# A change to a kernel

A Trainium2 kernel in raw Bass. Each change is traced through the code before it is run; then its result is given, and at the end why.

## The inputs

From the reference program:

~~~python
kernel_name = 'mk_gnn_ffn_d2_gnn_r32_44c3b0'
~~~

The reference program's inputs, by name, type and shape:

~~~text
x: float32 [3125, 256]
src: int32 [53125]
dst: int32 [53125]
edge_attr_64: float32 [53125, 64]
L0_gnn_Wq: float32 [256, 256]
L0_gnn_Wk: float32 [256, 256]
L0_gnn_Wv: float32 [256, 256]
L0_gnn_We: float32 [64, 8]
L0_gnn_Wo: float32 [256, 256]
L0_gnn_bo: float32 [256]
L0_ffn_W1: float32 [256, 1024]
L0_ffn_b1: float32 [1024]
L0_ffn_Wg: float32 [1024, 8]
L0_ffn_bg: float32 [8]
L0_ffn_Wd: float32 [8, 1024, 256]
L0_ffn_bd: float32 [8, 256]
L1_gnn_W1: float32 [256, 256]
L1_gnn_W2: float32 [256, 256]
L1_gnn_b: float32 [256]
L1_ffn_Wr: float32 [256, 8]
L1_ffn_br: float32 [8]
L1_ffn_ln_g: float32 [8, 256]
L1_ffn_ln_b: float32 [8, 256]
L1_ffn_W1: float32 [8, 256, 1024]
L1_ffn_b1: float32 [8, 1024]
L1_ffn_W2: float32 [8, 1024, 256]
L1_ffn_b2: float32 [8, 256]
~~~

## The kernel

This version passes the check below. Parts that the changes do not touch are left out, as marked.

~~~python
from contextlib import ExitStack
import concourse.bass as bass
from concourse import mybir
F32 = mybir.dt.float32
BF16 = mybir.dt.bfloat16
I32 = mybir.dt.int32
ALU = mybir.AluOpType
ACT = mybir.ActivationFunctionType
AX = mybir.AxisListType
N_NODES, D = 3125, 256
N_EDGES, ED = 53125, 64
H, DH = 8, 32
X, C = 8, 1024
P = 125
T = N_NODES // P
G = 5
NG = T // G
# ... lines 18 to 29 left out
R = 42
# ... lines 31 to 33 left out
KD, KC = D // 128, C // 128
S = 128
NB0 = (N_NODES + X * (S - 1)) // S
# ... lines 37 to 39 left out
LN_EPS = 1e-5
# ... lines 41 to 43 left out
class Order:
    def __init__(self, sem):
        self.sem, self.n, self.base = sem, 0, 0
    def link(self, eng, ins):
        ins.then_inc(self.sem, 1)
        self.n += 1
        eng.wait_ge(self.sem, self.base + self.n)
    def turn(self, i, per):
        self.base, self.start, self.per = i * per, self.n, per
# ... lines 53 to 55 left out
def build(nc, x, src, dst, edge_attr_64, L0_gnn_Wq, L0_gnn_Wk, L0_gnn_Wv, L0_gnn_We, L0_gnn_Wo, L0_gnn_bo,
# ... lines 57 to 59 left out
    def sb(ctx, name, shape, dt=F32):
        return ctx.enter_context(nc.sbuf_tensor(name, shape, dt))
    def sb_high(ctx, name, shape, dt=F32):
        return ctx.enter_context(nc.sbuf_tensor(name, shape, dt, side="right"))
    def ps(ctx, name, shape, dt=F32):
        return ctx.enter_context(nc.psum_tensor(name, shape, dt))
    def sem(name):
        return top.enter_context(nc.semaphore(name))
    def dram(name, shape, dt=F32):
        return nc.dram_tensor(name, shape, dt, kind="Internal").ap()
    def rows_of_tiles(a):
        return a.rearrange("(t p) d -> p t d", p=P)
    with top:
        q_rows = dram("q_rows", [N_NODES, D])
        k_rows = dram("k_rows", [KB * R, 3 * D], BF16)
        ranks = dram("ranks", [E * J])
        locals_ = dram("locals_", [(NK + 1) * G * E], BF16)
        bases = dram("bases", [1, NK * BW], I32)
# ... lines 78 to 86 stand in the diff
        n_rows = sb(top, "n_rows", [128, T, D])
        n_sb = n_rows[0:P]
        nT = n_rows[:].rearrange("p t d -> p (t d)")[:, 0:T * KD * P].rearrange("p (n c) -> p n c", c=P)
        ident = sb(top, "ident", [128, 128])
        iota_row = sb(top, "iota_row", [E, P])
        before = sb(top, "before", [E, E])
        ones = sb(top, "ones", [128, 128])
        rank8 = sb(top, "rank8", [P, T, X])
        src_i = sb(top, "src_i", [E, J], I32)
        dst_i = sb(top, "dst_i", [E, J], I32)
        dst_f = sb(top, "dst_f", [E, J])
        same = sb(top, "same", [E, J])
# ... lines 99 to 108 left out
        gate = sb(top, "gate", [P, 2, T])
        from_i = sb(top, "from_i", [S, NB1], I32)
        to_i = sb(top, "to_i", [S, NB1], I32)
        gate_i = sb(top, "gate_i", [S, NB1], I32)
        block_e = sb(top, "block_e", [1, NB1], I32)
        block_w = sb(top, "block_w", [1, NB1], I32)
# ... lines 115 to 119 left out
        tile_n = sb(top, "tile_n", [P, G, D])
        exp_par = sb(top, "exp_par", [128, X, KC + 2 * KD])
        b1_0 = sb(top, "b1_0", [128, KC])
        dve_order = Order(sem("dve_order"))
# ... lines 124 to 128 left out
        def inverse_root(v, y, a, t):
            link = lambda ins: dve_order.link(v, ins)
            link(nc.vector.tensor_scalar(y.bitcast(I32), a.bitcast(I32), 1, None, ALU.logical_shift_right))
            link(nc.vector.tensor_scalar(y.bitcast(I32), y.bitcast(I32), -1.0, float(0x5F3759DF), ALU.mult, ALU.add))
            for _ in range(3):
                link(nc.vector.tensor_tensor(t, y, y, ALU.mult))
                link(nc.vector.scalar_tensor_tensor(t, t, -0.5, a, ALU.mult, ALU.mult))
                link(nc.vector.scalar_tensor_tensor(y, t, 1.5, y, ALU.add, ALU.mult))
# ... lines 137 to 169 left out
        s_xr = [sem0(f"x{n}_loaded") for n in range(1, NG)]
# ... lines 171 to 175 left out
        s_run, s_runpre, s_rank, s_rankst, s_rankd, s_local, s_localst, s_base = (sem0(n) for n in (
# ... lines 177 to 186 left out
        s_got = [sem(f"rows{g}_gathered") for g in range(GQ)]
# ... lines 188 to 221 left out
            below = sb(st, "below", [P, G, J], BF16)
# ... lines 223 to 587 left out
        score = sb(top, "score", [E, H, J])
# ... lines 589 to 689 left out
            def _(pool):
                for n in range(AHEAD, NK):
                    if n >= GQ:
                        pool.wait_ge(s_free, n - GQ + 1)
                    for u in range(G):
                        nc.gpsimd.indirect_dma_start(out=qr[:, n % GQ, u, :], out_offset=None, in_=q_rows,
                                                     in_offset=bass.IndirectOffsetOnAxis(ap=src_t[:, n, u:u + 1], axis=0))\
                          .then_inc(s_got[n % GQ], 16)
                for s in sems0:
                    pool.sem_clear(s)
# ... lines 700 to 882 left out
        x_sb = sb(top, "x_sb", [P, T, D])
        carry_on = sb(top, "carry_on", [E, T, P])
        over = sb(top, "over", [P, T, H])
# ... lines 886 to 899 left out
        with ExitStack() as st:
# ... lines 901 to 907 left out
            first = sb(st, "first", [E, 2, J])
# ... lines 909 to 923 left out
            def _(sp):
# ... lines 925 to 929 left out
                sp.dma_start(next_i[FULL - 1:FULL, :], dst[FULL * J:FULL * J + 1].rearrange("(p j) -> p j", p=1),
                             allow_slow_non_contiguous=True).then_inc(s_next, 16)
                for n in range(4):
                    sp.wait_ge(s_dot[n], 16)
                for a, b in HALVES:
                    sp.dma_start(x_sb[a:b], rows_of_tiles(x)[a:b]).then_inc(s_xback, 16)
                sp.dma_start(bo[:], L0_gnn_bo.partition_broadcast(P)).then_inc(s_xback, 16)
                sp.dma_start(wo[:], L0_gnn_Wo.rearrange("(k p) d -> p k d", p=128)).then_inc(s_w3, 16)
                sp.dma_start(w1[:], L0_ffn_W1.rearrange("(k p) d -> p k d", p=128)).then_inc(s_w3, 16)
# ... lines 939 to 944 left out
            def _(pool):
                nc.gpsimd.iota(carry_on[:], pattern=[[P, T], [1, P]], base=0, channel_multiplier=0,
                               allow_small_or_imprecise_dtypes=True).then_inc(s_targets, 1)
                for s in sems1:
                    pool.sem_clear(s)
                pool.wait_ge(s_sumst, 16)
                for t in range(G):
                    nc.gpsimd.indirect_dma_start(out=den[:, t, :], out_offset=None, in_=expsum_rows,
                                                 in_offset=bass.IndirectOffsetOnAxis(ap=end_i[:, t:t + 1], axis=0))\
                      .then_inc(s_group[0], 16)
            @block.scalar
            def _(act):
                act.dma_start(w_v[:], L0_gnn_Wv.rearrange("(k p) d -> p k d", p=128)).then_inc(s_wv, 16)
                act.sem_inc(s_v0e, 2)
                for t in range(T):
                    act.wait_ge(s_v0, t + 1)
                    nc.scalar.activation(v_sb[:, t, :], psV[0:P, t % 2, 0:D], ACT.Copy).then_inc(s_v0e, 1)
                for h in range(H):
                    act.wait_ge(s_m, h + 1)
                    nc.scalar.activation(fmax[:, h, :], rmax[:, h, :], ACT.Exp).then_inc(s_ex, 1)
# ... lines 965 to 988 left out
            def _(v):
# ... lines 990 to 1011 left out
                nc.vector.tensor_copy(cols[:, LAST, :], dst_f[:, J - 1:J].to_broadcast([E, H])).then_inc(s_rows, 1)
# ... lines 1013 to 1039 left out
                for h in range(H):
                    nc.vector.tensor_tensor(rmax[:, h, :], score[:, h, :], rmax[:, h, :], ALU.subtract).then_inc(s_m, 1)
# ... lines 1042 to 1046 left out
                link(nc.vector.tensor_tensor(x_sb[:], x_sb[:], bo[:].unsqueeze(1).to_broadcast([P, T, D]), ALU.add))
                v.wait_ge(s_over, 1)
                link(nc.vector.tensor_copy(over[:].rearrange("p t h -> p (t h)"), psO[0:P, 0:T * H]))
        for s in sems1:
            nc.release_semaphore(s)
        sems2 = []
# ... lines 1053 to 1072 stand in the diff
            psT = ps(st, "psT3", [128, 3, 512])
# ... lines 1074 to 1092 stand in the diff
                    nc.gpsimd.indirect_dma_start(out=den[:, t, :], out_offset=None, in_=expsum_rows,
                                                 in_offset=bass.IndirectOffsetOnAxis(ap=end_i[:, t:t + 1], axis=0))\
                      .then_inc(s_group[t // G], 16)
            @block.vector
            def _(v):
                def weights(i):
                    tiles = slice(i * G, (i + 1) * G)
                    link = lambda ins: dve_order.link(v, ins)
# ... lines 1101 to 1107 left out
                def weigh(i):
                    tiles = slice(i * G, (i + 1) * G)
                    if i:
                        v.wait_ge(s_trA, i)
                    nc.vector.tensor_tensor(tile_a[:].rearrange("p u (h d) -> p (u h) d", h=H),
                                            v_sb[:, tiles, :].rearrange("p u (h d) -> p (u h) d", h=H),
                                            attn[:, tiles, :].rearrange("p u h -> p (u h)").unsqueeze(2)
                                            .to_broadcast([P, G * H, DH]), ALU.mult).then_inc(s_agg, 1)
                def update(i):
                    tiles = slice(i * G, (i + 1) * G)
                    v.wait_ge(s_o3, i + 1)
                    dve_order.link(v, nc.vector.tensor_tensor(x_sb[:, tiles, :], x_sb[:, tiles, :],
                                                              psO[0:P, :].rearrange("p (u d) -> p u d", d=D)[:, 0:G, :], ALU.add))
                    v.sem_inc(s_res, 1)
                    if i:
# ... lines 1123 to 1129 stand in the diff
                weights(0)
                weigh(0)
                weights(1)
                weigh(1)
                update(0)
                dve_order.link(v, nc.vector.tensor_scalar(degree[:], counts[:, 0, :], 1.0, None, ALU.max))
                inverse_root(v, rsq_deg[:], degree[:], root_t[:, 0:T])
                v.sem_inc(s_root3, 1)
                for i in range(2, NG):
                    weights(i)
                for i in range(1, NG):
# ... lines 1141 to 1147 stand in the diff
                    act.wait_ge(s_trA, i + 1)
                    fetch_turned(tT, psT).then_inc(s_tA, 1)
                def gelus(i):
                    act.wait_ge(s_trB, i + 1)
                    for b in range(3):
                        u, w = 2 * b, min(2, G - 2 * b)
                        last = nc.scalar.activation(nT[:, :, u * P:(u + w) * P].rearrange("x k (u p) -> x u k p", u=w),
                                                    psT[:, b, 0:w * KD * P].rearrange("x (u k p) -> x u k p", u=w, k=KD), ACT.Copy)
                    last.then_inc(s_tB, 1)
                    for n in range(2 * KC):
                        m, f = n // 2, n % 2
                        act.wait_ge(s_h3, i * 2 * KC + n + 1)
                        nc.scalar.activation(hT[:, m, f * HALF[0]:f * HALF[0] + HALF[f]], psH[:, n % 2, 0:HALF[f]], ACT.Gelu,
                                             bias=b1_0[:, m:m + 1]).then_inc(s_ge3, 1)
                def keep_logits(i):
                    for f in range(2):
# ... lines 1164 to 1169 stand in the diff
                    gelus(i)
# ... lines 1171 to 1176 stand in the diff
            def _(pe):
                def turn_aggregate(i):
                    pe.wait_ge(s_agg, i + 1)
                    if i == 1:
                        pe.wait_ge(s_tA, 1)
                    elif i:
                        pe.wait_ge(s_tB, i - 1)
                    turn_tiles(pe, psT, tile_a).then_inc(s_trA, 1)
                def project(i):
# ... lines 1186 to 1191 stand in the diff
                                                    start=(k == 0), stop=(k == KD - 1))
                    last.then_inc(s_o3, 1)
                def turn_normed(i):
                    pe.wait_ge(s_n3, i + 1)
                    pe.wait_ge(s_tA, min(i + 2, NG))
                    turn_tiles(pe, psT, tile_n).then_inc(s_trB, 1)
                def hidden(i):
                    pe.wait_ge(s_tB, i + 1)
                    for n in range(2 * KC):
                        m, f = n // 2, n % 2
                        if n >= 2:
                            pe.wait_ge(s_ge3, i * 2 * KC + n - 1)
                        elif i:
                            pe.wait_ge(s_lg3e, i * 2 + n - 1)
                        for k in range(KD):
                            last = nc.tensor.matmul(psH[:, n % 2, 0:HALF[f]], w1[:, k, m * 128:(m + 1) * 128],
                                                    nT[:, k, f * HALF[0]:f * HALF[0] + HALF[f]],
                                                    start=(k == 0), stop=(k == KD - 1))
                        last.then_inc(s_h3, 1)
                def gate_logits(i):
                    pe.wait_ge(s_ge3, (i + 1) * 2 * KC)
                    for f in range(2):
                        for m in range(KC):
                            at = 32 * (m % 4)
                            last = nc.tensor.matmul(psH[at:at + X, f, 0:HALF[f]], wg[:, m, :],
# ... lines 1217 to 1222 stand in the diff
                        last = nc.tensor.matmul(psT[0:P, 2, D + t * X:D + (t + 1) * X], logitsT[:, t * P:(t + 1) * P], fold[:],
                                                start=True, stop=True)
                    return last
                pe.wait_ge(s_w3, 64)
# ... lines 1227 to 1230 left out
                for i in range(NG):
                    turn_normed(i)
                    if i + 1 < NG:
                        project(i + 1)
                    hidden(i)
                    if i:
                        fold_logits(i - 1)
# ... lines 1238 to 1243 stand in the diff
        def route(name, picks, n_blocks, done, ahead):
            s_pick, s_cum, s_onehot, s_map, s_iota, s_places, s_inblk, s_apart, s_onehot_act = (sem(name + n) for n in (
                "_picked", "_counted", "_one_hots", "_mapped", "_iota", "_places", "_in_blocks", "_slots_apart", "_one_hots_by_act"))
            s_gates, s_gturn, s_gkept, s_gst = (sem(name + n) for n in (
                "_gates_ready", "_gates_turned", "_gates_kept", "_gates_stored"))
            by_act = range(0, T) if picks == 2 else range(16, T)
            by_dve = range(0, by_act.start)
            with ExitStack() as st:
# ... lines 1252 to 1260 left out
                run = sb(st, name + "run", [P, T, X])
# ... lines 1262 to 1291 left out
                psG = ps(st, name + "psG", [128, 512])
                gate_t = sb(st, name + "gate_t", [picks * T, P])
                block = st.enter_context(nc.Block(no_gpsimd_drain=True))
                @block.sync
                def _(sp):
                    if ahead:
                        for i in range(NG):
# ... lines 1299 to 1302 left out
                            for a, b in HALVES:
                                sp.dma_start(rows_of_tiles(tok1)[a:b, i * G:(i + 1) * G, :], n_sb[a:b, i * G:(i + 1) * G, :])\
                                  .then_inc(s_tok[1], 16)
                        for e in range(AHEAD8, X):
# ... lines 1307 to 1315 stand in the diff
                    nc.gpsimd.iota(step[:], pattern=[[0, X], [S, T]], base=0, channel_multiplier=0,
                                   allow_small_or_imprecise_dtypes=True).then_inc(s_iota, 1)
                    nc.gpsimd.iota(b_of[:], pattern=[[1, n_blocks], [0, X]], base=0, channel_multiplier=0,
                                   allow_small_or_imprecise_dtypes=True).then_inc(s_iota, 1)
                    for row, n in ((row_s, S), (row_b, n_blocks)):
                        nc.gpsimd.iota(row[:], pattern=[[1, n]], base=0, channel_multiplier=0,
                                       allow_small_or_imprecise_dtypes=True).then_inc(s_iota, 1)
                    nc.gpsimd.iota(t_num[:], pattern=[[T, picks], [1, T]], base=0, channel_multiplier=0,
                                   allow_small_or_imprecise_dtypes=True).then_inc(s_iota, 1)
                    nc.gpsimd.iota(spare[:], pattern=[[0, n_blocks // 2], [S, 2]], base=N_NODES, channel_multiplier=1,
                                   allow_small_or_imprecise_dtypes=True).then_inc(s_iota, 1)
                    for s in done:
                        pool.sem_clear(s)
                @block.scalar
                def _(act):
# ... lines 1331 to 1338 stand in the diff
                    if picks == 1:
                        name_rows(0)
                    k = picks - 1
                    act.wait_ge(s_places, 1)
# ... lines 1343 to 1349 left out
                    if picks == 2:
                        name_rows(1)
                @block.tensor
                def _(pe):
                    pe.wait_ge(s_pick, 3)
# ... lines 1355 to 1363 stand in the diff
                            pe.wait_ge(s_onehot_act, 2)
                        for t in range(T):
                            last = nc.tensor.matmul(psM[0:S, 0:2 * n_blocks], in_slot[:, k, t, :],
                                                    named[:, k, t].rearrange("p a b -> p (a b)"),
                                                    start=(k == 0 and t == 0), stop=(k == picks - 1 and t == T - 1))
                    last.then_inc(s_map, 1)
                @block.vector
                def _(v):
# ... lines 1372 to 1375 left out
                    if picks == 1:
                        link(nc.vector.tensor_tensor(logits[:], logits[:], gate_b[:].unsqueeze(1).to_broadcast([P, T, X]), ALU.add))
                        link(nc.vector.tensor_reduce(col[:, 0, :], logits[:], AX.X, ALU.max))
                        nc.vector.tensor_tensor(work[:], logits[:], over_e(0), ALU.subtract).then_inc(s_pick, 1)
# ... lines 1380 to 1391 left out
                    v.sem_inc(s_gates, 1)
# ... lines 1393 to 1447 left out
        def experts(name, n_blocks, tok, s_tok, total, s_base, W1, W2, b2, own_w1):
            s_x0 = [sem(f"{name}_rows{n}") for n in range(2)]
            s_w1 = [sem(f"{name}_w1_{n}_loaded") for n in range(2)] if own_w1 else None
            s_w2 = [sem(f"{name}_w2_{n}_loaded") for n in range(2)]
            s_tr, s_xT, s_h, s_ge, s_y, s_ye = (sem(name + n) for n in (
                "_turned", "_xT_ready", "_hidden", "_gelu", "_y_done", "_y_ready"))
            s_yst = [sem(f"{name}_y{n}_stored") for n in range(2)]
            turns = n_blocks // 2
            assert n_blocks == 2 * turns
            with ExitStack() as st:
                w1 = [sb(st, f"{name}w1_{n}", [128, KD, C]) for n in range(2)] if own_w1 else [w1_common]
                w2 = None if own_w1 else [sb(st, f"{name}w2_{n}", [128, KC, D]) for n in range(2)]
                b2r = [sb(st, f"{name}b2_{n}", [S, D]) for n in range(2)]
# ... lines 1461 to 1463 left out
                hT = [sb(st, f"{name}hT_{n}", [128, KC, S]) for n in range(2)]
                yr = [sb(st, f"{name}yr_{n}", [S, D if own_w1 else 2 * D]) for n in range(2)]
                y_own = None if own_w1 else sb(st, f"{name}y_own", [S, D])
                y_stats = None if own_w1 else sb(st, f"{name}y_stats", [S, 6])
                y_mean = None if own_w1 else sb(st, f"{name}y_mean", [S, 2])
                y_root = None if own_w1 else sb(st, f"{name}y_root", [S, 3])
                par = [sb(st, f"{name}par_{n}", [128, KC + 2 * KD]) for n in range(2)]
                psT = ps(st, name + "psT", [128, 2, 512])
                psH = [ps(st, f"{name}psH{n}", [128, C]) for n in range(2)]
                psY = ps(st, name + "psY", [128, 2, 512])
                exp_flat = exp_par[:].rearrange("p e c -> p (e c)")
                npar = KC + 2 * KD
                s_yg, s_gate = sem(name + "_y_weighed"), [sem(f"{name}_gate{n}_loaded") for n in range(2)]
                s_xb = None if own_w1 else [sem(f"{name}_base{n}_loaded") for n in range(2)]
                block = st.enter_context(nc.Block(no_gpsimd_drain=True))
# ... lines 1479 to 1508 left out
                    def load_rows(b):
                        pool.wait_ge(s_tr, b + 1)
                        nc.gpsimd.indirect_dma_start(out=xr[b % 2][:], out_offset=None, in_=tok,
                                                     in_offset=bass.IndirectOffsetOnAxis(ap=from_i[:, b:b + 1], axis=0))\
                          .then_inc(s_x0[b % 2], 16)
# ... lines 1514 to 1517 left out
                    def load_base(b):
                        if b >= 2:
                            pool.wait_ge(s_yst[b % 2], 16 * (b // 2))
                        nc.gpsimd.indirect_dma_start(out=yr[b % 2][:, 0:D + 1], out_offset=None, in_=base0,
                                                     in_offset=bass.IndirectOffsetOnAxis(ap=from_i[:, b:b + 1], axis=0))\
                          .then_inc(s_xb[b % 2], 16)
                    def store_pairs(b):
                        pool.wait_ge(s_yg, b + 1)
                        nc.gpsimd.indirect_dma_start(out=total, out_offset=bass.IndirectOffsetOnAxis(ap=to_i[:, b:b + 1], axis=0),
                                                     in_=yr[b % 2][:], in_offset=None).then_inc(s_yst[b % 2], 16)
# ... lines 1528 to 1557 left out
                def _(act):
                    act.sem_inc(s_ge, 2)
                    with act.Fori(0, turns) as t:
                        for s in range(2):
                            for m in range(KC):
                                if m % (KC // 2) == 0:
                                    act.wait_ge(s_h, (t * 2 + s) * 2 + 5 + m // (KC // 2))
                                last = nc.scalar.activation(hT[s][:, m, :], psH[s][:, m * 128:(m + 1) * 128], ACT.Gelu,
                                                            bias=par[s][:, m:m + 1] if own_w1 else b1_0[:, m:m + 1])
                            last.then_inc(s_ge, 1)
                @block.tensor
                def _(pe):
                    def turn(t, s):
                        pe.wait_ge(s_x0[s], (t + 1) * 16)
                        for k in range(KD):
                            last = nc.tensor.transpose(psT[:, s, k * 128:(k + 1) * 128], xr[s][:, k * 128:(k + 1) * 128], ident[:])
                        last.then_inc(s_tr, 1)
# ... lines 1575 to 1587 left out
                    def experts_of(at):
                        if not own_w1:
                            return (None, None)
                        return nc.values_load_multi_w_load_instructions(
                            block_w[0:1, at], engines=[mybir.EngineType.PE], min_val=0, max_val=(X - 1) * KC,
                            skip_runtime_bounds_check_because="a block's expert is held below the number of experts")[1]
                    def output(t, s, first):
                        b = t * 2 + s
                        if not own_w1:
                            pe.wait_ge(s_w2[s], (t + 1) * 32)
                        pe.wait_ge(s_ge, b + 3)
                        pe.wait_ge(s_ye, b + 1)
                        for m in range(KC):
                            w = w2[s][:, m, :] if first is None else \
                                w2_all[:, bass.ds(first + m, 1), :].rearrange("p a d -> p (a d)")
                            last = nc.tensor.matmul(psY[:, s, 0:D], hT[s][:, m, :], w, start=(m == 0), stop=(m == KC - 1))
                        last.then_inc(s_y, 1)
                    pe.sem_inc(s_tr, 2)
# ... lines 1606 to 1608 left out
                    if not own_w1:
                        pe.wait_ge(s_w1c, 16)
# ... lines 1611 to 1613 left out
                    with pe.Fori(0, turns - 1) as t:
                        first = experts_of(bass.ds(t * 2, 2))
# ... lines 1616 to 1621 left out
                    first = experts_of(slice(n_blocks - 2, n_blocks))
# ... lines 1623 to 1626 left out
                def _(v):
                    def fetch_rows(t, s, order):
# ... lines 1629 to 1634 left out
                        v.wait_ge(s_tr, b + 3)
# ... lines 1636 to 1643 left out
                    def fetch_output(t, s, slot_used=True):
                        b = t * 2 + s
                        if slot_used:
                            v.wait_ge(s_yst[s], t * 16)
# ... lines 1648 to 1651 left out
                        v.wait_ge(s_y, b + 1)
                        v.sem_inc(carrier, 1)
                        dve_order.link(v, nc.vector.tensor_tensor(yr[s][:], psY[:, s, 0:D], b2r[s][:], ALU.add))
                        v.sem_inc(s_ye, 1)
                        v.wait_ge(s_gate[s], (t + 1) * 16)
                        v.sem_inc(carrier, 1)
                        nc.vector.tensor_scalar(yr[s][:], yr[s][:], gate_s[s][:, 0:1], None, ALU.mult).then_inc(s_yg, 1)
                    def finish_rows(t, s):
                        b = t * 2 + s
                        link = lambda ins: dve_order.link(v, ins)
                        rows, mean, var = yr[s][:, 0:D], y_mean[:, 0:1], y_root[:, 0:1]
                        v.wait_ge(s_y, b + 1)
                        v.sem_inc(carrier, 1)
                        link(nc.vector.tensor_tensor(y_own[:], psY[:, s, 0:D], b2r[s][:], ALU.add))
                        v.sem_inc(s_ye, 1)
                        v.wait_ge(s_gate[s], (t + 1) * 16)
                        v.sem_inc(carrier, 1)
                        v.wait_ge(s_xb[s], (t + 1) * 16)
# ... lines 1670 to 1678 left out
                        nc.vector.tensor_scalar(yr[s][:, D:2 * D], rows, mean, y_root[:, 1:2], ALU.subtract, ALU.mult).then_inc(s_yg, 1)
                    v.sem_inc(s_ye, 2)
# ... lines 1681 to 1690 left out
                    with v.Fori(1, turns - 1) as t:
                        dve_order.turn(t - 1, 4 if own_w1 else 2 * FINISH_LINKS)
                        for s in range(2):
                            fetch_rows(t + 1, s, bass.ds(t * 2 + s + 2, 1))
# ... lines 1695 to 1697 left out
                                finish_rows(t, s)
                    dve_order.leave(turns - 2)
                    for s in range(2):
                        if own_w1:
# ... lines 1702 to 1715 stand in the diff
        s_got7 = [sem(f"rows7_{g}_gathered") for g in range(GI)]
        PG = tuple(range(7, NK, 2))
        NP = len(PG)
        AT = 3
# ... lines 1720 to 1723 left out
        s_chunk = [sem(f"f_chunk{n}_loaded") for n in range(AT)]
# ... lines 1725 to 1728 left out
        with ExitStack() as st:
# ... lines 1730 to 1742 left out
            block = st.enter_context(nc.Block(no_gpsimd_drain=True))
# ... lines 1744 to 1752 left out
            def _(pool):
                for n in range(NK):
                    if n >= GI:
                        pool.wait_ge(s_free7, n - GI + 1)
                    for u in range(G):
                        if by_pe(n, u):
                            continue
                        nc.gpsimd.indirect_dma_start(out=fr[:, n % GI, u, :], out_offset=None, in_=f_rows,
                                                     in_offset=bass.IndirectOffsetOnAxis(ap=f_at[:, n * G + u:n * G + u + 1], axis=0))\
                          .then_inc(s_got7[n % GI], 16)
# ... lines 1763 to 1782 left out
            def _(v):
# ... lines 1784 to 1789 left out
                def low_part(m):
                    _, whole, part = piece(m)
                    v.wait_ge(s_mid7, m + 1)
                    nc.vector.tensor_tensor(part[2], whole, part[1], ALU.subtract).then_inc(s_lo7, 1)
                def one_hots(k):
                    v.wait_ge(s_named7, k + 1)
                    nc.vector.tensor_tensor(onehot[:, k % 2], psP[0:P, k % 2, D:D + E].unsqueeze(1).to_broadcast([P, T, E]),
                                            node_f[:].unsqueeze(2).to_broadcast([P, T, E]), ALU.is_equal).then_inc(s_oh7, 1)
# ... lines 1798 to 1810 left out
                nc.vector.tensor_copy(cols7[:], src_i[:, PG[0] * G + G - 1::2 * G]).then_inc(s_cols7, 1)
# ... lines 1812 to 1967 left out
            def _(pool):
                for t in range(T):
                    nc.gpsimd.indirect_dma_start(out=gr_rows[:, t, :], out_offset=None, in_=run_rows,
                                                 in_offset=bass.IndirectOffsetOnAxis(ap=end_i[:, t:t + 1], axis=0))\
                      .then_inc(s_group[t // G], 16)
                pool.wait_ge(s_inv, 1)
                for i in range(OWN_ACT, NG):
                    tiles = slice(i * G, (i + 1) * G)
                    nc.gpsimd.tensor_tensor(n_sb[:, tiles, :], gr[:, tiles, :], inv_own[:, tiles].unsqueeze(2).to_broadcast([P, G, D]),
                                            ALU.mult).then_inc(s_ownv, 1)
                pool.wait_ge(s_ownv, NG - OWN_ACT)
# ... lines 1979 to 2227 left out
            def _(act):
                act.dma_start(out[PARTS11[0][0]:PARTS11[0][1]].rearrange("(n r) d -> n (r d)", r=5),
                              sum1[PARTS11[0][0]:PARTS11[0][1]].rearrange("(n r) d -> n (r d)", r=5)).then_inc(s_out, 16)
            @block.sync
            def _(sp):
                sp.dma_start(out[PARTS11[1][0]:PARTS11[1][1]].rearrange("(n r) d -> n (r d)", r=5),
                             sum1[PARTS11[1][0]:PARTS11[1][1]].rearrange("(n r) d -> n (r d)", r=5)).then_inc(s_out, 16)
                sp.dma_start(out[PARTS11[1][1]:N_NODES], sum1[PARTS11[1][1]:N_NODES]).then_inc(s_out, 16)
                sp.wait_ge(s_out, 48)
# ... lines 2237 to 2254 left out
~~~

## The check

Each version is built for the chip and then run in the instruction-level simulator with its race detector on. The run must end, and the outputs must be finite and agree with the reference within bounds. A version can fail by a data race, a semaphore race, a deadlock, NaN or inf, wrong values, a read of memory that it has not written, or a refusal by the build. The simulator fills memory that was never written with NaN and refuses most reads of bytes that still belong to an earlier tile.

## Change 1, to the kernel above

~~~diff
--- before.py
+++ after.py
@@ -78,9 +78,9 @@
         dot_rows = dram("dot_rows", [H, E * J])
         expsum_rows = dram("expsum_rows", [E * J, H])
         run_rows = dram("run_rows", [E * J, D])
-        tok0 = dram("tok0", [N_NODES, D])
+        hidden0 = dram("hidden0", [N_NODES, C])
         tok1 = dram("tok1", [N_NODES, D])
-        base0 = dram("base0", [N_NODES, D + 1])
+        base0 = dram("base0", [N_NODES, D + 2])
         pair_rows = dram("pair_rows", [N_NODES + 2 * S, 2 * D])
         sum1 = dram("sum1", [N_NODES + 2 * S, D])
         gate_rows = dram("gate_rows", [2 * N_NODES, 1])
@@ -1053,20 +1053,28 @@
         def sem2(name):
             sems2.append(nc.alloc_semaphore(name=name))
             return sems2[-1]
-        s_agg, s_trA, s_tA, s_trB, s_tB, s_o3, s_n3, s_kept3, s_h3, s_ge3, s_lg3, s_lg3e = (sem2(n) for n in (
-            "agg_ready", "agg_turned", "aggT_ready", "n3_turned", "n3T_ready", "o3_done", "n3_ready", "n3_kept",
+        s_agg, s_trA, s_tA, s_trB, s_tB, s_o3, s_n3, s_hturn, s_h3, s_ge3, s_lg3, s_lg3e = (sem2(n) for n in (
+            "agg_ready", "agg_turned", "aggT_ready", "n3_turned", "n3T_ready", "o3_done", "n3_ready", "hidden_turned",
             "h3_done", "gelu3_done", "logits3_done", "logits3_kept"))
         s_lgT, s_res, s_fold = sem2("logits_turned"), sem2("residual_ready"), sem2("fold_made")
-        s_root3 = sem2("degree_roots_ready")
+        s_root3, s_hcv, s_hca = sem2("degree_roots_ready"), sem2("hidden_kept_by_vector"), sem2("hidden_kept_by_scalar")
         s_tok = [sem(f"tokens{n}_stored") for n in range(2)]
         s_base = [sem(f"residual{n}_stored") for n in range(2)]
+        s_w2f = sem("first_w2_loaded")
         HALF = (313, 312)
+        EARLY = 5
+        w2f_ctx = ExitStack()
+        w2_first = sb_high(w2f_ctx, "w2_first", [128, X * KC, D])
+        h_far = sb_high(w2f_ctx, "h_far", [P, G - 3, C])
+        h_near = score[0:P].rearrange("p h j -> p (h j)")[:, 0:3 * C].rearrange("p (u c) -> p u c", c=C)
         with ExitStack() as st:
-            tile_a = sb(st, "tile_a", [P, G, D])
-            tT = sb(st, "tT3", [128, G * KD, P])
-            nT = sb(st, "nT3", [128, KD, G * P])
-            hT = sb(st, "hT3", [128, KC, G * P])
-            logitsT = sb(st, "logitsT", [128, N_NODES])
+            late = w2_first[:, EARLY * KC:, :].rearrange("p k d -> p (k d)")
+            tile_a = late[0:P, 0:G * D].rearrange("p (u d) -> p u d", d=D)
+            tT = late[:, G * D:G * D + G * KD * P].rearrange("p (n c) -> p n c", c=P)
+            logitsT = late[:, G * (D + KD * P):G * (D + KD * P) + N_NODES]
+            n_flat = n_rows[:].rearrange("p t d -> p (t d)")
+            hT = n_flat[:, 0:KC * G * P].rearrange("p (k c) -> p k c", k=KC)
+            nT = n_flat[:, KC * G * P:(KC + KD) * G * P].rearrange("p (k c) -> p k c", k=KD)
             fold = sb(st, "fold", [128, X])
             den2 = sb(st, "den2", [P, G, H])
             degree = sb(st, "degree", [P, T])
@@ -1074,19 +1082,32 @@
             psO = ps(st, "psO3", [128, 3 * 512])
             psH = ps(st, "psH3", [128, 2, 512])
             block = st.enter_context(nc.Block(no_gpsimd_drain=True))
+            def hidden_half(j):
+                u, at = j // 2, j % 2 * 512
+                return (h_near[:, u] if u < 3 else h_far[:, u - 3])[:, at:at + 512]
             @block.sync
             def _(sp):
                 sp.dma_start(sum1[N_NODES:N_NODES + 2 * S], x[0:2 * S]).then_inc(s_base[1], 16)
                 sp.wait_ge(s_root3, 1)
                 sp.dma_start(rows_of_tiles(base0[:, D:D + 1]), rsq_deg[:].unsqueeze(2), allow_slow_non_contiguous=True).then_inc(s_base[0], 16)
-                with sp.Fori(0, NG) as i:
-                    sp.wait_ge(s_kept3, i + 1)
+                def keep_base(i):
+                    sp.wait_ge(s_res, i + 1)
                     for a, b in HALVES:
-                        sp.dma_start(rows_of_tiles(base0[:, 0:D])[a:b, bass.ds(i * G, G), :], x_sb[a:b, bass.ds(i * G, G), :])\
+                        sp.dma_start(rows_of_tiles(base0[:, 0:D])[a:b, i * G:(i + 1) * G, :], x_sb[a:b, i * G:(i + 1) * G, :])\
                           .then_inc(s_base[0], 16)
+                def keep_hidden(i):
+                    sp.wait_ge(s_hcv, (i + 1) * G)
+                    sp.wait_ge(s_hca, (i + 1) * G)
                     for a, b in HALVES:
-                        sp.dma_start(rows_of_tiles(tok0)[a:b, bass.ds(i * G, G), :], n_sb[a:b, bass.ds(i * G, G), :])\
-                          .then_inc(s_tok[0], 16)
+                        sp.dma_start(rows_of_tiles(hidden0)[a:b, i * G:i * G + 3, :], h_near[a:b]).then_inc(s_tok[0], 16)
+                        sp.dma_start(rows_of_tiles(hidden0)[a:b, i * G + 3:(i + 1) * G, :], h_far[a:b]).then_inc(s_tok[0], 16)
+                for e in range(EARLY):
+                    sp.dma_start(w2_first[:, e * KC:(e + 1) * KC, :], L0_ffn_Wd[e].rearrange("(k p) d -> p k d", p=128)).then_inc(s_w2f, 16)
+                keep_base(0)
+                for i in range(1, NG):
+                    keep_base(i)
+                    keep_hidden(i - 1)
+                keep_hidden(NG - 1)
             @block.gpsimd
             def _(pool):
                 for t in range(G, T):
@@ -1123,7 +1144,12 @@
                         v.wait_ge(s_trB, i)
                     dve_order.link(v, normalise(v, lambda u: x_sb[:, i * G + u, :], lambda u: tile_n[:, u, :]))
                     v.sem_inc(s_n3, 1)
-                    nc.vector.tensor_tensor(n_sb[:, tiles, :], tile_n[:], tile_n[:], ALU.max).then_inc(s_kept3, 1)
+                def keep_hidden(i):
+                    if i:
+                        v.wait_ge(s_tok[0], 64 * i)
+                    for j in range(0, 2 * G, 2):
+                        v.wait_ge(s_hturn, i * 2 * G + j + 1)
+                        nc.vector.tensor_copy(hidden_half(j), psO[0:P, j % 3 * 512:(j % 3 + 1) * 512]).then_inc(s_hcv, 1)
                 dve_order.link(v, nc.vector.tensor_tensor(fold[:], ident[:, 0:X], ident[:, 32:32 + X], ALU.add))
                 dve_order.link(v, nc.vector.tensor_tensor(fold[:], fold[:], ident[:, 64:64 + X], ALU.add))
                 nc.vector.tensor_tensor(fold[:], fold[:], ident[:, 96:96 + X], ALU.add).then_inc(s_fold, 1)
@@ -1141,7 +1167,9 @@
                     if i + 1 < NG:
                         weigh(i + 1)
                     update(i)
-                v.wait_ge(s_kept3, NG)
+                    keep_hidden(i - 1)
+                keep_hidden(NG - 1)
+                v.wait_ge(s_hcv, NG * G)
             @block.scalar
             def _(act):
                 def fetch_aggregate(i):
@@ -1164,6 +1192,12 @@
                         act.wait_ge(s_lg3, i * 2 + f + 1)
                         at = i * G * P + f * HALF[0]
                         nc.scalar.activation(logitsT[:, at:at + HALF[f]], psH[:, f, 0:HALF[f]], ACT.Copy).then_inc(s_lg3e, 1)
+                def keep_hidden(i):
+                    if i:
+                        act.wait_ge(s_tok[0], 64 * i)
+                    for j in range(1, 2 * G, 2):
+                        act.wait_ge(s_hturn, i * 2 * G + j + 1)
+                        nc.scalar.activation(hidden_half(j), psO[0:P, j % 3 * 512:(j % 3 + 1) * 512], ACT.Copy).then_inc(s_hca, 1)
                 fetch_aggregate(0)
                 fetch_aggregate(1)
                 for i in range(NG):
@@ -1171,6 +1205,8 @@
                     if i + 2 < NG:
                         fetch_aggregate(i + 2)
                     keep_logits(i)
+                    keep_hidden(i)
+                act.wait_ge(s_hca, NG * G)
                 act.wait_ge(s_lgT, 1)
                 nc.scalar.activation(logits[:].rearrange("p t e -> p (t e)"), psT[0:P, 2, D:D + T * X], ACT.Copy)
             @block.tensor
@@ -1186,6 +1222,9 @@
                     pe.wait_ge(s_tA, i + 1)
                     if i:
                         pe.wait_ge(s_res, i)
+                    if i > 1:
+                        pe.wait_ge(s_hcv, (i - 1) * G)
+                        pe.wait_ge(s_hca, (i - 1) * G)
                     for u in range(G):
                         for k in range(KD):
                             last = nc.tensor.matmul(psO[0:P, u * D:(u + 1) * D], tT[:, u * KD + k, :], wo[:, k, :],
@@ -1217,6 +1256,19 @@
                                                     hT[:, m, f * HALF[0]:f * HALF[0] + HALF[f]],
                                                     start=(m < 4), stop=(m >= KC - 4))
                         last.then_inc(s_lg3, 1)
+                def turn_hidden(i):
+                    pe.wait_ge(s_res, min(i + 2, NG))
+                    if i:
+                        pe.wait_ge(s_hcv, i * G)
+                        pe.wait_ge(s_hca, i * G)
+                    for j in range(2 * G):
+                        u, first = j // 2, j % 2 * (KC // 2)
+                        if j >= 3:
+                            pe.wait_ge((s_hca, s_hcv)[j % 2], i * G + (j - 3) // 2 + 1)
+                        for n in range(KC // 2):
+                            at = j % 3 * 512 + n * 128
+                            last = nc.tensor.transpose(psO[0:P, at:at + 128], hT[:, first + n, u * P:(u + 1) * P], ident[:])
+                        last.then_inc(s_hturn, 1)
                 def fold_logits(i):
                     pe.wait_ge(s_lg3e, 2 * i + 2)
                     for t in range(i * G, (i + 1) * G):
@@ -1238,6 +1290,7 @@
                     if i + 2 < NG:
                         turn_aggregate(i + 2)
                     gate_logits(i)
+                    turn_hidden(i)
                 fold_logits(NG - 1).then_inc(s_lgT, 1)
         v_ctx.close()
         f_at = dst_i
@@ -1307,9 +1360,15 @@
                             sp.dma_start(w2_all[:, e * KC:(e + 1) * KC, :], L1_ffn_W2[e].rearrange("(k p) d -> p k d", p=128))\
                               .then_inc(s_w2_all, 16)
                     if picks == 1:
-                        sp.dma_start(w1_common[:], L0_ffn_W1.rearrange("(k p) c -> p k c", p=128)).then_inc(s_w1c, 16)
-                    sp.wait_ge(s_gkept, 1)
-                    sp.dma_start(gate_rows[0:picks * N_NODES].rearrange("(n p) a -> n (p a)", p=P), gate_t[:]).then_inc(s_gst, 16)
+                        for e in range(EARLY, X):
+                            sp.dma_start(w2_first[:, e * KC:(e + 1) * KC, :], L0_ffn_Wd[e].rearrange("(k p) d -> p k d", p=128))\
+                              .then_inc(s_w2f, 16)
+                        sp.wait_ge(s_gates, 1)
+                        sp.dma_start(rows_of_tiles(base0[:, D + 1:D + 2]), gate[:, 0, :].unsqueeze(2), allow_slow_non_contiguous=True)\
+                          .then_inc(s_gst, 16)
+                    else:
+                        sp.wait_ge(s_gkept, 1)
+                        sp.dma_start(gate_rows.rearrange("(n p) a -> n (p a)", p=P), gate_t[:]).then_inc(s_gst, 16)
                     sp.wait_ge(s_gst, 16)
                 @block.gpsimd
                 def _(pool):
@@ -1331,8 +1390,9 @@
                     if picks == 1:
                         act.wait_ge(s_pick, 1)
                         nc.scalar.activation(prob[:], work[:], ACT.Exp).then_inc(s_pick, 1)
-                    act.wait_ge(s_gturn, 1)
-                    nc.scalar.activation(gate_t[:], psG[0:picks * T, 0:P], ACT.Copy).then_inc(s_gkept, 1)
+                    if picks == 2:
+                        act.wait_ge(s_gturn, 1)
+                        nc.scalar.activation(gate_t[:], psG[0:picks * T, 0:P], ACT.Copy).then_inc(s_gkept, 1)
                     def name_rows(k):
                         act.wait_ge(s_inblk, k + 1)
                         nc.scalar.activation(named[:, k, :, 0, :], in_block[:, k], ACT.Copy, scale=p_num[:, 0:1]).then_inc(s_onehot_act, 1)
@@ -1355,9 +1415,10 @@
                     nc.tensor.matmul(psN[0:P, 0:T * X], before[0:P, 0:P], both[:].rearrange("p t e -> p (t e)"), start=True, stop=True)
                     nc.tensor.matmul(psN[0:P, T * X:2 * T * X], ones[0:P, 0:P], both[:].rearrange("p t e -> p (t e)"),
                                      start=True, stop=True).then_inc(s_cum, 1)
-                    pe.wait_ge(s_gates, 1)
-                    nc.tensor.transpose(psG[0:picks * T, 0:P], gate[:, 0:picks, :].rearrange("p k t -> p (k t)"), ident[0:P, 0:P])\
-                      .then_inc(s_gturn, 1)
+                    if picks == 2:
+                        pe.wait_ge(s_gates, 1)
+                        nc.tensor.transpose(psG[0:picks * T, 0:P], gate[:, 0:picks, :].rearrange("p k t -> p (k t)"), ident[0:P, 0:P])\
+                          .then_inc(s_gturn, 1)
                     for k in range(picks):
                         pe.wait_ge(s_onehot, k + 1)
                         if k == picks - 1:
@@ -1702,14 +1763,143 @@
                             fetch_output(turns - 1, s)
                         else:
                             finish_rows(turns - 1, s)
-        w1_ctx = ExitStack()
-        w1_common = sb(w1_ctx, "w1_common", [128, KD, C])
-        s_w1c = sem("common_w1_loaded")
         route("r0", 1, NB0, sems2, False)
         for s in sems2:
             nc.release_semaphore(s)
-        experts("m0", NB0, tok0, s_tok[0], pair_rows, s_base[0], L0_ffn_W1, L0_ffn_Wd, L0_ffn_bd, False)
-        w1_ctx.close()
+        def first_experts(n_blocks):
+            s_rows0 = [sem(f"m0_rows{n}") for n in range(2)]
+            s_b2 = [sem(f"m0_b2_{n}_loaded") for n in range(2)]
+            s_xb = [sem(f"m0_base{n}_loaded") for n in range(4)]
+            s_yst = [sem(f"m0_y{n}_stored") for n in range(4)]
+            s_tr, s_hT, s_y, s_ye, s_yg = (sem("m0" + n) for n in ("_turned", "_hT_ready", "_y_done", "_y_ready", "_y_finished"))
+            turns = n_blocks // 2
+            assert n_blocks == 2 * turns and n_blocks % 4 == 0
+            with ExitStack() as st:
+                hr = [sb(st, f"m0hr_{n}", [S, C]) for n in range(2)]
+                hT = [sb(st, f"m0hT_{n}", [128, KC, S]) for n in range(2)]
+                b2r = [sb(st, f"m0b2_{n}", [S, D]) for n in range(2)]
+                yr = sb(st, "m0yr", [S, 4, 2 * D])
+                y_own = sb(st, "m0y_own", [S, 2, D])
+                y_stats = sb(st, "m0y_stats", [S, 2, 6])
+                y_mean = sb(st, "m0y_mean", [S, 2, 2])
+                y_root = sb(st, "m0y_root", [S, 3, 2])
+                psT = ps(st, "m0psT", [128, 2, C])
+                psY = ps(st, "m0psY", [128, 2, 512])
+                block = st.enter_context(nc.Block(no_gpsimd_drain=True))
+                @block.sync
+                def _(sp):
+                    with sp.Fori(0, turns) as t:
+                        for s in range(2):
+                            e = sp.value_load(block_e[0:1, bass.ds(t * 2 + s, 1)], min_val=0, max_val=X - 1)
+                            sp.wait_ge(s_ye, t * 2 + s + 1)
+                            sp.dma_start(b2r[s][:], L0_ffn_bd[bass.ds(e, 1), :].to_broadcast([S, D])).then_inc(s_b2[s], 16)
+                @block.gpsimd
+                def _(pool):
+                    def load_rows(b):
+                        pool.wait_ge(s_tr, b + 1)
+                        nc.gpsimd.indirect_dma_start(out=hr[b % 2][:], out_offset=None, in_=hidden0,
+                                                     in_offset=bass.IndirectOffsetOnAxis(ap=from_i[:, b:b + 1], axis=0))\
+                          .then_inc(s_rows0[b % 2], 16)
+                    def load_base(b):
+                        if b >= 4:
+                            pool.wait_ge(s_yst[b % 4], 16 * (b // 4))
+                        nc.gpsimd.indirect_dma_start(out=yr[:, b % 4, 0:D + 2], out_offset=None, in_=base0,
+                                                     in_offset=bass.IndirectOffsetOnAxis(ap=from_i[:, b:b + 1], axis=0))\
+                          .then_inc(s_xb[b % 4], 16)
+                    def store_pairs(b):
+                        pool.wait_ge(s_yg, b + 1)
+                        nc.gpsimd.indirect_dma_start(out=pair_rows, out_offset=bass.IndirectOffsetOnAxis(ap=to_i[:, b:b + 1], axis=0),
+                                                     in_=yr[:, b % 4, :], in_offset=None).then_inc(s_yst[b % 4], 16)
+                    pool.wait_ge(s_tok[0], 64 * NG)
+                    load_rows(0)
+                    load_rows(1)
+                    pool.wait_ge(s_base[0], 32 * NG + 16)
+                    load_base(0)
+                    load_base(1)
+                    load_rows(2)
+                    load_rows(3)
+                    load_base(2)
+                    load_base(3)
+                    for b in range(n_blocks):
+                        if b + 4 < n_blocks:
+                            load_rows(b + 4)
+                        if b and b + 3 < n_blocks:
+                            load_base(b + 3)
+                        store_pairs(b)
+                    for q in range(4):
+                        pool.wait_ge(s_yst[q], 16 * (n_blocks // 4))
+                @block.scalar
+                def _(act):
+                    with act.Fori(0, turns) as t:
+                        for s in range(2):
+                            act.wait_ge(s_tr, t * 2 + s + 3)
+                            for n in range(2):
+                                last = nc.scalar.activation(hT[s][:, n * 4:(n + 1) * 4, :].rearrange("p k c -> p (k c)"),
+                                                            psT[:, s, n * 512:(n + 1) * 512], ACT.Copy)
+                            last.then_inc(s_hT, 1)
+                @block.tensor
+                def _(pe):
+                    def turn(t, s):
+                        pe.wait_ge(s_rows0[s], (t + 1) * 16)
+                        for m in range(KC):
+                            last = nc.tensor.transpose(psT[:, s, m * 128:(m + 1) * 128], hr[s][:, m * 128:(m + 1) * 128], ident[:])
+                        last.then_inc(s_tr, 1)
+                    def experts_of(at):
+                        return nc.values_load_multi_w_load_instructions(
+                            block_w[0:1, at], engines=[mybir.EngineType.PE], min_val=0, max_val=(X - 1) * KC,
+                            skip_runtime_bounds_check_because="a block's expert is held below the number of experts")[1]
+                    def output(t, s, first):
+                        b = t * 2 + s
+                        pe.wait_ge(s_hT, b + 1)
+                        pe.wait_ge(s_ye, b + 1)
+                        for m in range(KC):
+                            last = nc.tensor.matmul(psY[:, s, 0:D], hT[s][:, m, :],
+                                                    w2_first[:, bass.ds(first + m, 1), :].rearrange("p a d -> p (a d)"),
+                                                    start=(m == 0), stop=(m == KC - 1))
+                        last.then_inc(s_y, 1)
+                    pe.sem_inc(s_tr, 2)
+                    turn(0, 0)
+                    turn(0, 1)
+                    pe.wait_ge(s_w2f, 16 * X)
+                    with pe.Fori(0, turns - 1) as t:
+                        first = experts_of(bass.ds(t * 2, 2))
+                        output(t, 0, first[0])
+                        turn(t + 1, 0)
+                        output(t, 1, first[1])
+                        turn(t + 1, 1)
+                    first = experts_of(slice(n_blocks - 2, n_blocks))
+                    output(turns - 1, 0, first[0])
+                    output(turns - 1, 1, first[1])
+                @block.vector
+                def _(v):
+                    link = lambda ins: dve_order.link(v, ins)
+                    def finish_pair(t):
+                        for s in range(2):
+                            b, q = t * 2 + s, (t * 2 + s) % 4
+                            rows = yr[:, q, 0:D]
+                            v.wait_ge(s_b2[s], 16 * (t + 1))
+                            v.wait_ge(s_y, b + 1)
+                            link(nc.vector.tensor_tensor(y_own[:, s], psY[:, s, 0:D], b2r[s][:], ALU.add))
+                            v.sem_inc(s_ye, 1)
+                            v.wait_ge(s_xb[q], 16 * (b // 4 + 1))
+                            link(nc.vector.scalar_tensor_tensor(rows, y_own[:, s], yr[:, q, D + 1:D + 2], rows, ALU.mult, ALU.add))
+                            link(nc.vector.bn_stats(y_stats[:, s], rows))
+                            link(nc.vector.bn_aggr(y_mean[:, s], y_stats[:, s]))
+                        at = t * 2 % 4
+                        link(nc.vector.tensor_scalar(y_root[:, 0], y_mean[:, :, 1], LN_EPS, None, ALU.add))
+                        inverse_root(v, y_root[:, 1], y_root[:, 0], y_root[:, 2])
+                        link(nc.vector.tensor_tensor(y_root[:, 1], y_root[:, 1], yr[:, at:at + 2, D], ALU.mult))
+                        for s in range(2):
+                            nc.vector.tensor_scalar(yr[:, at + s, D:2 * D], yr[:, at + s, 0:D], y_mean[:, s, 0:1], y_root[:, 1, s:s + 1],
+                                                    ALU.subtract, ALU.mult).then_inc(s_yg, 1)
+                    v.sem_inc(s_ye, 2)
+                    nc.vector.tensor_scalar(f_at[:], src_i[:], 2.0, 1.0, ALU.mult, ALU.add)
+                    for t in range(turns):
+                        if t:
+                            v.wait_ge(s_yg, 2 * t)
+                        finish_pair(t)
+        first_experts(NB0)
+        w2f_ctx.close()
         s_sum = [sem(f"sums{n}_loaded") for n in range(NG)]
         f_rows = pair_rows.rearrange("n (a d) -> (n a) d", a=2)
         s_free7, s_acc, s_kept7, s_accst = (sem(n) for n in ("rows7_free", "sums7_ready", "sums7_kept", "sums7_stored"))
~~~

### Trace

1. Hunks in diff order.
- DRAM: `tok0` becomes `hidden0` [3125,1024]; `base0` gains a column.
- Block setup: `s_kept3` gives way to `s_hturn`, `s_hcv`, `s_hca`; adds `s_w2f`, `w2_first`, `h_far`, `h_near` (over `score`). `tile_a`, `tT`, `logitsT` move into `w2_first`, and `hT`, `nT` into `n_rows`.
- Sync: unrolled base and hidden stores, plus five weight loads.
- Vector and scalar: `keep_hidden` copies from `psO`.
- PE: `project` gains waits; `turn_hidden` writes `psO`.
- Route: gate goes straight to `base0`, with three more weight loads.
- `experts("m0")` is replaced by `first_experts`; `w1_common` goes.

2. Do the views fit? G=5, P=125, KD=2, KC=8. `late` has 24*256=6144 floats; `logitsT` ends at 2530+3125=5655. `n_rows` has 25*256=6400; `hT` takes 5000 and `nT` 1250, ending at 6250. `h_near` needs 3072 floats of `score`'s H*J. J=420 with E=128, giving 3360. The early weights fill slices 0 to 39 and `late` starts at 40, so those DMAs miss the scratch.

3. Could `hT` be overwritten while PE transposes it? Scalar's `gelus(i+1)` follows `keep_hidden(i)`, whose last trip j=9 waits `s_hturn` at 10i+10, meaning every transpose of batch i is done. `gate_logits(i)` is earlier on PE, where matmuls complete in program order as the Trainium skill states under TensorE. The order holds. `nT` is rewritten only after the `s_h3` waits of the previous trip.

4. `psO` banks. PE writes bank j%3. At j=3 it waits `(s_hca, s_hcv)[1]`, the vector count, at 5i+1; j=0 was vector's first copy. At j=4 it waits scalar at 5i+1; j=1 was scalar's first. At j=9 it waits vector at 5i+4; j=6 is vector's fourth. Each matches the copy that frees the bank. At any moment the live j values are three consecutive ones, so PE, vector and scalar use different banks, as the skill's PSUM page requires.

5. `project` against `turn_hidden`. `project(2)` waits both counts at 5, so batch 0 was fetched. `project(4)` waits 15, batches 0 to 2, and `turn_hidden(2)` is the last one before it. `turn_hidden(0)` waits `s_res` 2, so `update(1)` has read `project(1)`'s output. `turn_hidden(4)` waits 5. No overlap of projections and transposes remains.

6. Deadlock in this block? Vector at i=1: `weigh(2)`, `update(1)` (needs `project(1)`, which PE issues before `hidden(0)`), then `keep_hidden(0)`. PE's `turn_aggregate(2)` needs `weigh(2)`, which is earlier on vector. `turn_hidden(0)` needs `update(1)`, also earlier than `keep_hidden(0)`. Scalar runs `gelus(0)`, `fetch_aggregate(2)`, `keep_logits(0)`, `keep_hidden(0)`, matching PE order. The last trip: vector runs `update(4)`, `keep_hidden(3)`, `keep_hidden(4)`. Every wait has an earlier producer.

7. Reuse of `h_near`/`h_far`. Four DMAs of 16 per batch make 64, and both copiers wait `64 * i`. Sync issues `keep_hidden(i)` only at `s_hcv`, `s_hca` ≥5(i+1), so a later batch cannot fill an earlier count. Sync's `keep_base(i)` before `keep_hidden(i-1)` needs `s_res` i+1, which vector raises before `keep_hidden(i-1)`. `s_res` comes after the linked add, so `x_sb` is final when stored.

8. Shapes. `hT[:, first + n, u*P:(u+1)*P]` is [128,125], transposed to [125,128]. Half j holds columns j%2*512 of tile u, and store rows t=i*5+u agree. The copies are fp32 from PSUM on engines allowed to read it.

9. Route. `sp.wait_ge(s_gates, 1)` uses the same signal that PE used before reading `gate`. `s_gst` receives 16 and sync waits it. `s_gturn`, `s_gkept` and their waits are all skipped together for picks 1. Three late weight loads write scratch whose readers ended in the previous block: `s_lgT` follows the last PE read. `s_w2f` totals 8*16=128, which PE waits.

10. `first_experts` gathers: NB0=4141//128=32, turns 16, 32%4=0. Pool waits `s_tok[0]` 320 (5*64) and `s_base[0]` 176 (10*16+16). The gate column is covered by sync's `s_gst` wait before the block ends. `load_rows(2)` waits `s_tr` 3, turn of block 0 (initial 2). `load_base(4)` waits `s_yst[0]` 16, after `store_pairs(0)`. Loading stops at rows 31 (b=27) and base 31 (b=28). Each slot's semaphore has one DMA in flight.

11. Does pool stall before a needed load? At b=2, `load_rows(6)` needs turn of block 4, after `output` of block 2, which needs `s_ye` 3, raised by block 0. `load_base(5)` follows there, then `store_pairs(2)` needs pair 1, whose bases 2 and 3 were loaded at the start. At b=4, `load_rows(8)` needs output 4, hence block 2's add. The chain advances.

12. PE and scalar. `turn(t+1, s)` overwrites `psT[:, s]` after `output(t, s)` waited `s_hT` b+1, so scalar has read it. Scalar refills `hT[s]` at `s_tr` for block b+2, a PE instruction after block b's matmuls. `psY[:, s]` waits `s_ye` b+1. `psT` takes four banks, `psY` two.

13. Vector. Every dependent operation is linked; `v.wait_ge(s_yg, 2*t)` guards `y_root` and `y_mean`. Column D is read in a linked multiply before the final write of D:2D, and column D+1 by `scalar_tensor_tensor` earlier. `yr[:, at:at+2, D]` is [S,2], like `y_root[:, 1]`. `b2r[s]` is reloaded at `s_ye` b+1, after block b-2's add.

14. Which bytes have a new reader? `block_w` is now read for m0; formerly only `own_w1` read it. Its writer lies in lines 1393 to 1447, left out, so whether picks 1 fills it is undecided. Likewise left out: the allocations of `v_ctx`, total space, and other users of `score`.

15. Forecast: no printed line shows a fault. The riskiest new access is the `psO` sharing, closed by `pe.wait_ge((s_hca, s_hcv)[j % 2], i * G + (j - 3) // 2 + 1)` and `project`'s waits. The residual risk is `block_w` and allocation in unseen lines; a pass is expected.

Verdict before the run: it passes the check (chance of passing: 69 in 100).

### Result

The version failed with a data race.

~~~text
RaceCondition: Single-core race (core 0)
WRITE(pair_rows) without proper synchronization with prior op WRITE(pair_rows) that updates m0_y0_stored to 128, but this WRITE only waited on m0_y0_stored >= 112 since its last clear or decrement (32 increments before that are not counted). Both are SDMA packets (numbered per (queue, engine) ring, over the whole run, in the order their producers registered them): prior is packet #562 on SWDGE queue 0 (qPoolDynamic) engine 0; current is packet #564 on SWDGE queue 0 (qPoolDynamic) engine 0: same ring (engine 0), but no packet from #562 up to (not including) #564 carries DMB or WB, and a bit on  [cut]
Prior Instruction I-15059 :  PL DMACopy out=[dt.float32@pair_rows_set:[[512, 3381], [1, 512]]] in=[dt.float32@m0yr_set:[[2048, 128], [1, 512]], dt.int32@to_i_set+28:[[56, 128], [1, 1]], R[Pool_last_index_15057]] queue=qPoolDynamic mode=Copy oob_is_err=True cce_op=AluOpType.bypass single_packet=False ant_dge_precooked=False  update:S[m0_y0_stored]+=16
Current Instruction I-15067 :  PL DMACopy out=[dt.float32@pair_rows_set:[[512, 3381], [1, 512]]] in=[dt.float32@m0yr_set+1024:[[2048, 128], [1, 512]], dt.int32@to_i_set+30:[[56, 128], [1, 1]], R[Pool_last_index_15065]] queue=qPoolDynamic mode=Copy oob_is_err=True cce_op=AluOpType.bypass single_packet=False ant_dge_precooked=False  update:S[m0_y2_stored]+=16
~~~

## Trying a fix

Two scatters into `pair_rows` are unordered: the prior one reads `to_i_set+28`, block 28, and takes `m0_y0_stored` to 16*8 = 128; the current one reads `to_i_set+30`, block 30, behind a wait for only 112. That wait is `load_base(28)`'s. The message is cut after the ring remark. The iota for `spare` names rows by block parity, so likely unused slots of blocks 28 and 30 share spare rows. The removed `load_base` waited on the store two blocks back. With four buffers, `pool.wait_ge(s_yst[b % 4], 16 * (b // 4))` looks four back; issued three ahead, it still orders stores until `if b and b + 3 < n_blocks` ends at block 28. Stores 30 and 31 then lack waits for 28 and 29. `store_pairs` must supply both, keeping the four buffers and the two spare regions.

~~~diff
--- before.py
+++ after.py
@@ -1809,4 +1809,6 @@
                     def store_pairs(b):
                         pool.wait_ge(s_yg, b + 1)
+                        if b >= 2:
+                            pool.wait_ge(s_yst[(b - 2) % 4], 16 * ((b - 2) // 4 + 1))
                         nc.gpsimd.indirect_dma_start(out=pair_rows, out_offset=bass.IndirectOffsetOnAxis(ap=to_i[:, b:b + 1], axis=0),
                                                      in_=yr[:, b % 4, :], in_offset=None).then_inc(s_yst[b % 4], 16)
~~~

Store 30 now waits for `m0_y0_stored` at 128 and store 31 for `m0_y1_stored` at 128, so stores of one parity form a chain. The next increment of the awaited semaphore comes from store b + 2, issued after the wait, so no count is filled early. The awaited store needs nothing later from Pool, which excludes a deadlock. No memory is added. The remaining risk is a fault in the phases after block 30, which the run has not yet reached. Chance of passing: 86 in 100.

The patched version passed the check.

The run confirms that the added wait closes the race, and shows no further fault in the simulator; the patched version was not run on a chip. The patch cures the fault: its wait is new only for blocks 30 and 31, so what it gives up is the overlap of stores 28 with 30 and 31 and of 29 with 31. "The removed `load_base`" is inexact: it still stands in `experts`; only the `m0` call went.

## Why change 1 failed

The rule is in the Trainium skill's DMA page: a ring does not order a later write after an earlier write, and the full count of the completion semaphore shows that data has landed. Before the change, the two-slot reuse wait reached back to the previous store of the same parity through the last block, and so protected the shared destination as well as the buffer.

On a chip the writes are really unordered, but likely only in padding rows past N_NODES. The printed gather indices, `src_i` times two plus one, do not reach those (not run).

The trace in hindsight. Step 10 stopped short. It counted "base 31 (b=28)" correctly, then closed on "Each slot's semaphore has one DMA in flight". That protects the `yr` slots and the semaphore counts. It says nothing about the shared destination `pair_rows`, and no step asked what orders one store after another.

Step 11 ran trips 2 and 4 but not the tail. Trips 29 to 31 would have shown `store_pairs` with no `s_yst` wait ahead of it.

The `load_base` in `experts` gave the clue: its wait for the store two blocks back had a second use, which the four-slot wait no longer serves for the last stores.

Step 14 looked at unseen lines for residual risk, though the lines that leave the last stores unordered were printed. Step 15's "no printed line shows a fault" is therefore false, and it named the `psO` sharing as the riskiest access when the unordered stores to `pair_rows` were the fault.

To carry over. When a change deepens a buffer ring, check whether the old slot-reuse wait also ordered DMA writes that can land on the same bytes, and run the final trips, where guarded prefetches and their waits stop.
